# A change to a kernel

A Trainium2 kernel in raw Bass. Each change is traced through the code before it is run; then its result is given, and at the end why.

## The inputs

From the reference program:

~~~python
kernel_name = 'mk_prb_d2_jaxref_r8_318fe0'
~~~

The reference program's inputs, by name, type and shape:

~~~text
L0_attn_x: float32 [8, 256, 128]
L0_attn_gamma: float32 [1, 1, 128]
L0_attn_beta: float32 [1, 1, 128]
L0_attn_w_qkv: float32 [128, 384]
L0_attn_w_out: float32 [128, 128]
L0_attn_b_out: float32 [128]
L0_ffn_norm_scale: float32 [128]
L0_ffn_w_router: float32 [8, 128]
L0_ffn_w_up: float32 [8, 512, 128]
L0_ffn_w_down: float32 [8, 128, 256]
L1_attn_gamma: float32 [128]
L1_attn_w_q: float32 [128, 1024]
L1_attn_w_kv: float32 [128, 2048]
L1_attn_null_kv: float32 [16, 4, 64]
L1_attn_q_scale: float32 [64]
L1_attn_k_scale: float32 [64]
L1_attn_w_out: float32 [1024, 128]
L1_ffn_gate_w: float32 [8, 128]
L1_ffn_w13_weight: float32 [8, 512, 128]
L1_ffn_w2_weight: float32 [8, 128, 256]
~~~

## The kernel

This version passes the check below. Parts that the changes do not touch are left out, as marked.

~~~python
from contextlib import ExitStack
import numpy as np
import concourse.bass as bass
from concourse import mybir
F32 = mybir.dt.float32
F32R = mybir.dt.float32r
U32 = mybir.dt.uint32
ALU = mybir.AluOpType
ACT = mybir.ActivationFunctionType
AX = mybir.AxisListType
P = 128
B, S, D = 8, 256, 128
T = S // P
TILES = B * T
E = 8
HID = 256
HB = HID // P
H0, DH0 = 4, 32
H1, DH1 = 16, 64
HD1 = H1 * DH1
HP = H1 // 2
NULL = 2
KEYS = NULL + S
# ... lines 24 to 26 left out
HALF = 8
STEPS = T * HP
NS = B * STEPS
NULL_PARTS = (0, 32, 64)
NULL_ROWS = 96
FAR = 1e38
FMAX = float(np.finfo(np.float32).max)
# ... lines 34 to 40 stand in the diff
    return [float(np.float32(start * start ** i)) for i in range(H1)]
class Progress:
# ... lines 43 to 50 left out
def build(nc, x, w_small, w_up0, w_dn0, w_qk1, w_v1, w_out1, w_up1, w_dn1, null_k, null_v, consts, distance, out):
    ctx = ExitStack()
    with ctx:
        def sb(name, shape, dt=F32):
            return ctx.enter_context(nc.sbuf_tensor(name, shape, dt))
        def sem(name):
            return ctx.enter_context(nc.semaphore(name))
# ... lines 58 to 63 left out
        up_h = sb("up_h", [P, E, 2 * HID], F32R)
        up_l = sb("up_l", [P, E, 2 * HID], F32R)
        down = sb("down", [P, E, HB * D])
        wqk_h, wqk_l = (sb(f"wqk_{n}", [P, 2 * HD1], F32R) for n in "hl")
# ... lines 68 to 71 left out
        nk_ss = sb("nk_ss", [NULL * H1, 4])
        nvbd = sb("nvbd", [NULL_ROWS, T, HALF * DH1], F32R)
        qscale = sb("qscale", [P, 1])
        halves = sb("halves", [P, HALF])
        def cols(tile, table, name):
            at, n = table[name]
            return tile[:, at:at + n]
        ident, ones, head_mask, below, iota_neg, restart, tile_marks, slot_marks, lanes, tokens = (
            cols(cst, CONST, n) for n in ("ident", "ones", "head_mask", "below", "iota_neg", "restart", "tiles", "slots", "lanes", "tokens"))
        wq0, wk0, wv0 = (cols(small, SMALL, n) for n in ("wq0", "wk0", "wv0"))
        wout0, router0, router1 = (cols(small, SMALL, n) for n in ("wout0", "router0", "router1"))
        gamma0, beta0, rms_scale, gamma1 = (cols(small, SMALL, n) for n in ("gamma0", "beta0", "rms", "gamma1"))
# ... lines 84 to 102 left out
        both = sb("both", [P, E, TILES])
        rank = sb("rank", [P, E, TILES])
        before = sb("before", [P, 2 * E])
# ... lines 106 to 114 left out
        source = [sb(f"source{i}", [P, SLOTS], U32) for i in range(2)]
        past = sb("past", [1, SLOTS, E])
        slotf = sb("slotf", [1, SLOTS])
        slot_expert = [sb(f"slot_expert{i}", [1, SLOTS], U32) for i in range(2)]
        rho = sb("rho", [P, 2, TILES])
        share = sb("share", [P, 5, TILES])
        half_share = [sb(f"half_share{i}", [P, 2, TILES]) for i in range(2)]
# ... lines 122 to 147 left out
        qk = sb("qk", [P, 2, T, HD1])
        ss = sb("ss", [P, 2, T, H1])
        rn = sb("rn", [P, 2, T, H1])
        qkT = sb("qkT", [P, HP * (S + KEYS)])
# ... lines 152 to 154 left out
        th = [sb(f"th{i}", [P, HB * S]) for i in range(2)]
        mneg = sb("mneg", [P, T, H1])
        lsum = sb("lsum", [P, T, H1])
        rl = sb("rl", [P, T, H1])
        prb = [sb(f"prb{i}", [P, 2, KEYS]) for i in range(3)]
        prT_all = sb("prT_all", [P, 3 * 2 * S])
        prT = [prT_all[:, i * 2 * S:(i + 1) * 2 * S].rearrange("p (a n) -> p a n", a=2) for i in range(3)]
        pn3 = [sb(f"pn3_{i}", [P, NULL_ROWS]) for i in range(2)]
        pnT = sb("pnT", [NULL_ROWS, P], F32R)
# ... lines 164 to 185 stand in the diff
        def flat(t):
            return t[:].rearrange("p e n -> p (e n)")
        QUARTER = E * 2 * HID // 4
        def quarter(t, c):
            return flat(t)[:, c * QUARTER:(c + 1) * QUARTER]
        def raw_up(layer, c):
            if layer == 0:
                return bias[:].rearrange("p h n -> p (h n)")[:, c * QUARTER:(c + 1) * QUARTER]
            return moe_buf[:, c % 2 * QUARTER:(c % 2 + 1) * QUARTER]
        def two_banks(name):
            return ctx.enter_context(nc.psum_tensor(name, [P, 1024], F32))
        b_upA, b_upB, b_rest, b_last = two_banks("b_upA"), two_banks("b_upB"), two_banks("b_rest"), two_banks("b_last")
        b_gate, b_up = b_upA[:, 0:512], b_upA[:, 512:1024]
        b_sim = [b_upB[:, 0:512], b_upB[:, 512:1024]]
# ... lines 200 to 206 stand in the diff
        b_T1 = b_prT[:, S:2 * S]
        b_logit, b_count = b_y, b_prT
        pair_up = [b_upA, b_upB]
        pair_T = [b_pv, b_front]
        b_hidT, b_rows = b_prT, b_y
        x_in = [sem(f"x_in{g}") for g in range(B)]
        small_in, const_in, up0_in, dn0_in = (sem(n) for n in ("small_in", "const_in", "up0_in", "dn0_in"))
        wqk_in, wv_in, wout_in, dn1_in, null_in, dist_in = (sem(n) for n in ("wqk_in", "wv_in", "wout_in", "dn1_in", "null_in", "dist_in"))
        up1_in = [sem(f"up1_in{i}") for i in range(4)]
        half_set = sem("half_set")
        bias_set = sem("bias_set")
        qscale_set = sem("qscale_set")
        up_hi, up_lo = [sem(f"up_hi{i}") for i in range(2)], [sem(f"up_lo{i}") for i in range(2)]
        wqk_hi, wqk_lo = sem("wqk_hi"), sem("wqk_lo")
        null_dve, null_pool, null_pe = sem("null_dve"), sem("null_pool"), sem("null_pe")
        nv_in, nv_zero, nv_high, nv_set = (sem(n) for n in ("nv_in", "nv_zero", "nv_high", "nv_set"))
        row_stats, row_aggr, row_var, row_sd, row_r = (sem(n) for n in ("row_stats", "row_aggr", "row_var", "row_sd", "row_r"))
        z_set, z_turned, zT_set, xaT_set, logit_set, router0_set = (
            sem(n) for n in ("z_set", "z_turned", "zT_set", "xaT_set", "logit_set", "router0_set"))
        xf_set, keep_set, acc_set = sem("xf_set"), sem("keep_set"), sem("acc_set")
        counted, gap_exp = sem("counted"), sem("gap_exp")
        counted1, shift_exp = sem("counted1"), sem("shift_exp")
        kept = [sem(f"kept{i}") for i in range(2)]
        lane_hit, lanes_read, named_set = sem("lane_hit"), sem("lanes_read"), sem("named_set")
        bias_added = sem("bias_added")
# ... lines 232 to 239 left out
        mix_pe = {n: sem(f"mixpe_{n}") for n in ("qk", "vk", "ctx", "mix", "out")}
        mix_act = {n: sem(f"mixact_{n}") for n in ("kexp", "vk", "mix")}
        mix_dve = {n: sem(f"mixdve_{n}") for n in ("nkmax", "rksum", "qsT", "ctxT", "add")}
        pair_pe = {n: sem(f"pairpe_{n}") for n in ("turn", "up", "hidT", "down")}
        pair_act = {n: sem(f"pairact_{n}") for n in ("xh", "th", "hidT", "out")}
        pair_dve = {n: sem(f"pairdve_{n}") for n in ("xl", "ga", "hid")}
# ... lines 246 to 259 left out
        def unit_vectors(engine, n):
# ... lines 261 to 263 left out
            engine.tensor_tensor(part, part, norms.unsqueeze(2).to_broadcast([P, HALF, DH1]), ALU.mult).then_inc(unit, 1)
        def batch_at(s, late):
            b, off = divmod(s - late, STEPS)
# ... lines 267 to 269 left out
            return [m] if not off and 0 <= m < 8 * B else []
# ... lines 271 to 276 stand in the diff
        T1_AT = STEPS - 13
        TILE0 = 3 * STEPS - 1
        TILES1 = 2 * TILES + E - 1
        TILE_AT = [s for s in range(TILE0, NS) if s % STEPS < HP or s % 2][:TILES1]
# ... lines 281 to 286 left out
        def turned_back(s):
            return sum(at <= s for at in BACK_AT)
        def all_steps(*steps):
            for s in range(-STEPS, NS + 7):
                for step in steps:
                    step(s)
# ... lines 293 to 299 stand in the diff
        def ROUTED(name, layer=0):
            return routes[layer].sem, routes[layer].index[name]
        COUNT0 = (0, TILES * E)
# ... lines 303 to 309 stand in the diff
        def route_at(s):
# ... lines 311 to 315 left out
        def pair_th(s):
            return th[s % 2][:].rearrange("p (t n) -> p t n", t=2)
        def pair_half(s, which):
# ... lines 319 to 326 stand in the diff
            return slice(h * TILES // 2, (h + 1) * TILES // 2)
# ... lines 328 to 373 left out
        def _(pool):
            nc.gpsimd.memset(halves[:], -0.5).then_inc(half_set, 1)
# ... lines 376 to 378 left out
            for h in range(2):
                pool.wait_ge(row_r, 6 * h + 6)
# ... lines 381 to 389 stand in the diff
                nc.gpsimd.indirect_dma_start(out=room, out_offset=None, in_=normal_rows[layer],
                                             in_offset=bass.IndirectOffsetOnAxis(ap=source[layer][:, at:at + 1], axis=0)).then_inc(sem, 16)
            def pair_rows(s):
                if s >= 4:
                    pool.wait_ge(pair_pe["turn"], s - 3)
                for t in range(2):
# ... lines 396 to 410 stand in the diff
            nc.gpsimd.tensor_tensor(nvbd[low], raw_nv[low], nvbd[low].bitcast(F32), ALU.subtract).then_inc(nv_set, 1)
# ... lines 412 to 452 left out
                    row_roots(3)
# ... lines 454 to 460 stand in the diff
                    for i in range(4):
# ... lines 462 to 479 left out
                                .then_inc(rows_taken[b % 2], 16)
# ... lines 481 to 487 stand in the diff
            def turned(g):
                act.wait_ge(z_turned, g + 1)
                nc.scalar.activation(zT[:, g], turn_ring[g % 4][:, 0:S], ACT.Copy).then_inc(zT_set, 1)
            def attention_input(g):
# ... lines 492 to 499 stand in the diff
            nc.scalar.activation(share[:, 1], share[:, 0], ACT.Exp).then_inc(gap_exp, 1)
            act.wait_ge(keep_set, 3)
# ... lines 502 to 534 stand in the diff
            def split_qk(n):
                act.wait_ge(wqk_in, 16)
                c = slice(n * HD1, (n + 1) * HD1)
                nc.scalar.activation(wqk_h[:, c], raw_qk[:, c], ACT.Copy).then_inc(wqk_hi, 1)
            def null_values():
                act.wait_ge(nv_in, 48)
                act.wait_ge(nv_zero, 1)
# ... lines 542 to 551 stand in the diff
                    act.wait_ge(pair_pe["up"], s - 1)
                nc.scalar.activation(pair_h[s % 2][:], pair_T[s % 2][:, 0:2 * P], ACT.Copy).then_inc(pair_act["xh"], 1)
# ... lines 554 to 570 left out
            for s in range(PAIRS + 2):
# ... lines 572 to 577 left out
                if 1 <= s <= PAIRS:
# ... lines 579 to 581 left out
                if s == 5:
# ... lines 583 to 593 stand in the diff
                    if b >= 2:
                        act.wait_ge(pe_v, 4 * b - 4)
                    nc.scalar.activation(xaT[b % 2][:], b_T1, ACT.Copy, scale=gamma1).then_inc(act_xaT, 1)
# ... lines 597 to 649 left out
                    nc.scalar.activation(th[i % 2][:, 0:HID], b_gate[:, 0:HID], ACT.Tanh, scale=0.5).then_inc(tile_act["th"], 1)
# ... lines 651 to 686 left out
        def _(dve):
# ... lines 688 to 709 left out
            for g in range(B):
# ... lines 711 to 725 left out
                if g == 3:
                    dve.wait_ge(small_in, 16)
                    nc.vector.tensor_scalar(router0s[:], router0, rms_scale, None, ALU.mult).then_inc(router0_set, 1)
            dve.wait_ge(row_r, 12)
            nc.vector.tensor_tensor(ratio[:], ratio[:], rowr[:, 2], ALU.mult).then_inc(keep_set, 1)
# ... lines 731 to 736 stand in the diff
                return t.unsqueeze(1).to_broadcast([P, TILES, n])
# ... lines 738 to 761 left out
                nc.vector.tensor_tensor(both[:], by_expert(pick[0][:]), by_expert(pick[1][:]), ALU.add).then_inc(*f("both"))
# ... lines 763 to 767 left out
                nc.vector.tensor_copy(before[:], (b_count, b_gate)[layer][:, COUNT0[layer]:COUNT0[layer] + 2 * E]).then_inc(*f("before"))
# ... lines 769 to 792 left out
            def where(layer):
# ... lines 794 to 796 left out
                nc.vector.tensor_scalar(where_u[:, 0], flat_pos, P - 1, None, ALU.bitwise_and).then_inc(*f("lane"))
                nc.vector.tensor_scalar(where_u[:, 1], flat_pos, 7, None, ALU.logical_shift_right).then_inc(*f("tile"))
                dve.wait_ge(*ROUTED("tile", layer))
                nc.vector.tensor_copy(where_f[:], where_u[:]).then_inc(*f("where"))
            def mark_tiles(layer):
                dve.wait_ge(*ROUTED("where", layer))
                if layer:
                    dve.wait_ge(up_lo[1], 4)
                nc.vector.tensor_tensor(named, lanes[:, 0:SLOTS].unsqueeze(1).to_broadcast([P, 2 * TILES, SLOTS]),
# ... lines 806 to 814 stand in the diff
                dve.wait_ge(lanes_read, (layer + 1) * CHUNKS)
                nc.vector.tensor_copy(source[layer][:], b_source[layer]).then_inc(*routes[layer]("source"))
            def slots(layer):
                f = routes[layer]
                nc.vector.tensor_tensor(past[:], upto[0:1].unsqueeze(1).to_broadcast([1, SLOTS, E]),
                                        slot_marks[0:1].unsqueeze(2).to_broadcast([1, SLOTS, E]), ALU.is_le).then_inc(*f("past"))
                dve.wait_ge(*ROUTED("past", layer))
# ... lines 822 to 827 stand in the diff
                .then_inc(*routes[0]("lg"))
# ... lines 829 to 834 left out
            nc.vector.tensor_tensor(share[:, 0], best[:, 1], best[:, 0], ALU.subtract).then_inc(*routes[0]("gap"))
            ranks(0)
            bases(0)
            places(0)
# ... lines 839 to 864 stand in the diff
                    if g >= RING:
# ... lines 866 to 888 stand in the diff
                nc.vector.tensor_tensor(wqk_l[:, c], raw_qk[:, c], wqk_h[:, c].bitcast(F32), ALU.subtract).then_inc(wqk_lo, 1)
            def null_norms():
                dve.wait_ge(null_in, 16)
                nc.vector.tensor_tensor(nk_sq, nkw[:], nkw[:], ALU.mult).then_inc(null_dve, 1)
                dve.wait_ge(null_dve, 1)
                nc.vector.tensor_reduce(nk_ss[:, 0:2], nk_sq, AX.X, ALU.add).then_inc(null_dve, 1)
                dve.wait_ge(null_dve, 2)
                nc.vector.tensor_scalar(nk_ss[:, 0:2], nk_ss[:, 0:2], 1e-24, None, ALU.max).then_inc(null_dve, 1)
# ... lines 897 to 907 stand in the diff
                    dve.wait_ge(pair_pe["up"], s - 1)
                nc.vector.tensor_tensor(pair_l[s % 2][:], pair_T[s % 2][:, 0:2 * P], pair_h[s % 2][:].bitcast(F32), ALU.subtract)\
                    .then_inc(pair_dve["xl"], 1)
            def pair_act_on(s):
                dve.wait_ge(pair_act["th"], s + 1)
                nc.vector.scalar_tensor_tensor(out=pair_th(s), in0=pair_th(s), scalar=1.0, in1=pair_half(s, 1), op0=ALU.add, op1=ALU.mult)\
                    .then_inc(pair_dve["ga"], 1)
                dve.wait_ge(pair_dve["ga"], s + 1)
                nc.vector.tensor_tensor(pair_th(s), pair_half(s, 0), pair_th(s), ALU.mult).then_inc(pair_dve["hid"], 1)
            for s in range(2):
                pair_input(s)
            for s in range(PAIRS):
# ... lines 920 to 935 stand in the diff
                dve.wait_ge(rows_taken[b % 2], 16 * 2 * T * (b // 2 + 1))
                for c in [c for c in range(2) if c in parts]:
                    for t in range(T):
                        ins = nc.vector.scalar_tensor_tensor(out=mine[:, t], in0=taken_rows[b % 2][:, t, c],
                                                             scalar=half_share[0][:, c, T * b + t:T * b + t + 1], in1=mine[:, t],
                                                             op0=ALU.mult, op1=ALU.add)
# ... lines 942 to 1044 left out
                    nc.vector.tensor_tensor(share[:, 0], best[:, 0], best[:, 1], ALU.add).then_inc(*f("den"))
# ... lines 1046 to 1052 left out
            def route1(s):
                for r in route_at(s):
                    route1_part(r)
                if s == SOURCE0:
                    where(1)
                if s == SOURCE0 + 1:
                    mark_tiles(1)
# ... lines 1060 to 1067 stand in the diff
            def front(s):
                for b in batch_at(s, T1_AT + 1):
# ... lines 1070 to 1072 left out
                    nc.vector.tensor_tensor(xa_l[:], xaT[b % 2][:], xa_h[:].bitcast(F32), ALU.subtract).then_inc(dve_xa_l, 1)
# ... lines 1074 to 1091 left out
                    dve.wait_ge(tile_act["th"], i + 1)
# ... lines 1093 to 1095 left out
                    nc.vector.tensor_tensor(th[i % 2][:, 0:HID], b_gate[:, HID:2 * HID], th[i % 2][:, 0:HID], ALU.mult).then_inc(tile_dve["hid"], 1)
# ... lines 1097 to 1111 left out
            def scores(s):
# ... lines 1113 to 1156 left out
                for k in step_at(s, 1):
                    m, at = k // 4, k % 4 * 2 * NULL
# ... lines 1159 to 1164 left out
                    nc.vector.tensor_copy(copies.rearrange("p g (i c) -> p g i c", c=NULL),
                                          prb[k % 3][:, :, 0:NULL].unsqueeze(1).to_broadcast([P, 3, 2, NULL])).then_inc(dve_null, 1)
            def turned_outputs(s):
                for m in quad_at(s, 8):
                    dve.wait_ge(pe_oT, m + 1)
                    if m:
# ... lines 1171 to 1176 stand in the diff
                nc.vector.tensor_copy(kT[ch, :, 0:NULL], turned[ch, :, i]).then_inc(null_dve, 1)
            all_steps(scores, tile_parts, turned_outputs, rows, route1, last_rows, front, late_mixing)
        @block.tensor
        def _(pe):
# ... lines 1181 to 1184 left out
            def turn(g):
# ... lines 1186 to 1188 left out
                for t in range(T):
# ... lines 1190 to 1223 stand in the diff
                    for t in range(T):
                        nc.tensor.matmul(bk[:, t * P:(t + 1) * P], xaT_of(g)[:, t * P:(t + 1) * P], wv0, start=True, stop=True)
# ... lines 1226 to 1246 stand in the diff
            pe.wait_ge(*ROUTED("rank"))
# ... lines 1248 to 1265 stand in the diff
            pair_experts = {}
            def load_experts(s):
                if s < PAIRS:
                    pair_experts[s] = [pe.value_load(slot_expert[0][0:1, 2 * s + t:2 * s + t + 1], min_val=0, max_val=E - 1) for t in range(2)]
            def pair_ups(s):
                pe.wait_ge(pair_dve["xl"], s + 1)
                if s >= 2:
                    pe.wait_ge(pair_dve["hid"], s - 1)
                for t, e in enumerate(pair_experts[s]):
                    tok = slice(t * P, (t + 1) * P)
                    high = up_h[:, bass.ds(e, 1), :].rearrange("p e n -> p (e n)")
# ... lines 1277 to 1289 left out
            def pair_down(s):
                pe.wait_ge(pair_act["hidT"], s + 1)
                if s >= 1:
                    pe.wait_ge(pair_act["out"], s)
                for t, e in enumerate(pair_experts.pop(s)):
                    for a in range(HB):
                        ins = nc.tensor.matmul(b_rows[:, t * D:(t + 1) * D], hidT[s % 2][:, t * HB + a],
# ... lines 1297 to 1303 stand in the diff
            for s in range(2):
                pair_turn(s)
            for s in range(PAIRS + 2):
                if s < PAIRS:
                    pair_ups(s)
                if s + 2 < PAIRS:
                    pair_turn(s + 2)
                if s >= 2:
# ... lines 1312 to 1325 stand in the diff
            def project_v(ps, b, t, c):
# ... lines 1327 to 1386 left out
            def tile_parts(s):
# ... lines 1388 to 1398 left out
                    pe.wait_ge(tile_dve["hid"], i + 1)
# ... lines 1400 to 1404 left out
                for i in tile_at(s, 1):
                    if i == 0:
                        pe.wait_ge(up_lo[1], 4)
                    else:
                        pe.wait_ge(tile_dve["hid"], i)
# ... lines 1410 to 1412 left out
                    matmul3(b_gate, xf_h[:, mine], xf_l[:, mine], up_h[:, bass.ds(e, 1), :].rearrange("p e n -> p (e n)"),
                            up_l[:, bass.ds(e, 1), :].rearrange("p e n -> p (e n)")).then_inc(tile_pe["up"], 1)
# ... lines 1415 to 1421 stand in the diff
                    pe.wait_ge(rows_loaded[i % 4], PAIRS_LOADED + 16 * (i // 4 + 1))
# ... lines 1423 to 1453 left out
            def values(s):
                for k in step_at(s, 3):
# ... lines 1456 to 1461 left out
                    for i in range(2):
                        h = 2 * (p % HP) + i
                        at = (k % 4 * 2 + i) * DH1
# ... lines 1465 to 1513 left out
def table(widths):
    out, at = {}, 0
# ... lines 1516 to 1519 left out
SMALL, SMALL_COLS = table([("wq0", P), ("wk0", P), ("wv0", P), ("wout0", D), ("router0", E), ("router1", E), ("b_out", D),
                           ("gamma0", 1), ("beta0", 1), ("rms", 1), ("gamma1", 1), ("qs2", 1), ("ks2", 1)])
CONST, CONST_COLS = table([("ident", P), ("ones", P), ("head_mask", P), ("below", P), ("iota_neg", E), ("restart", P),
                           ("tiles", TILES), ("slots", SLOTS), ("lanes", P), ("tokens", 2 * TILES)])
def constants():
    c = np.zeros((P, CONST_COLS), np.float32)
    def put(name, a):
        at, n = CONST[name]
# ... lines 1528 to 1586 left out
~~~

## The check

Each version is built for the chip and then run in the instruction-level simulator with its race detector on. The run must end, and the outputs must be finite and agree with the reference within bounds. A version can fail by a data race, a semaphore race, a deadlock, NaN or inf, wrong values, a read of memory that it has not written, or a refusal by the build. The simulator fills memory that was never written with NaN and refuses most reads of bytes that still belong to an earlier tile.

## Change 1, to the kernel above

~~~diff
--- before.py
+++ after.py
@@ -34,7 +34,6 @@
 PAIRS = (2 * TILES + E) // 2
 SLOTS = 2 * PAIRS
 ROWS = SLOTS * P
-EARLY = 2
 RING = 6
 def slopes():
     start = 2.0 ** (-2.0 ** (-(np.log2(H1) - 3.0)))
@@ -164,22 +163,20 @@
         oT = sb("oT", [P, 4, P])
         x_all = qk[:, 0].rearrange("p t n -> p (t n)").rearrange("p (i d) -> p i d", d=D)
         z_all = qk[:, 1].rearrange("p t n -> p (t n)").rearrange("p (i d) -> p i d", d=D)
-        used_z = qk[:, 1].rearrange("p t n -> p (t n)")
         used_v = v[:].rearrange("p t n -> p (t n)")
-        def mix_room(g):
-            return used_z if g < EARLY else used_v
         def keT(g):
-            return mix_room(g)[:, g % 3 * S:(g % 3 + 1) * S]
+            return used_v[:, g % 3 * S:(g % 3 + 1) * S]
         def ctxT(g):
-            return mix_room(g)[:, 3 * S + g % 2 * P:3 * S + (g % 2 + 1) * P]
+            return used_v[:, 3 * S + g % 2 * P:3 * S + (g % 2 + 1) * P]
         def vk(g):
-            return mix_room(g)[:, 4 * S + g % 2 * 512:4 * S + (g % 2 + 1) * 512]
+            return used_v[:, 4 * S + g % 2 * 512:4 * S + (g % 2 + 1) * 512]
         def vk_parts(g):
             return vk(g).rearrange("p (a t c) -> p a t c", a=2, t=T)
         zT = qkT[:, 0:B * S].rearrange("p (b n) -> p b n", b=B)
         def xaT_of(g):
-            return qkT[:, (B + g) * S:(B + g + 1) * S] if g < EARLY else prT_all[:, (g - EARLY) * S:(g - EARLY + 1) * S]
+            return qkT[:, (B + g) * S:(B + g + 1) * S] if g < 2 else prT_all[:, (g - 2) * S:(g - 1) * S]
         named = moe_buf[:, 0:2 * TILES * SLOTS].rearrange("p (c t) -> p c t", t=SLOTS)
+        numbered = [wqk_l[:, 0:2 * TILES * SLOTS].rearrange("p (c t) -> p c t", t=SLOTS), named]
         raw_qk = v[:].rearrange("p t n -> p (t n)")
         dist = prb[0][:, 0]
         nk_sq = sq[0:NULL * H1, 0:2 * DH1].rearrange("p (a d) -> p a d", a=2)
@@ -200,7 +197,7 @@
         b_prT, b_y = b_rest[:, 0:512], b_rest[:, 512:1024]
         b_pv, b_front = b_last[:, 0:512], b_last[:, 512:1024]
         turn_ring = [b_gate, b_up, *b_sim]
-        mix_bank = [b_gate, b_up, b_gate, b_up, *b_sim, b_pv, b_y]
+        mix_bank = [b_gate, b_up, *b_sim, b_pv, b_y, b_gate, b_up]
         b_source = [b_prT[:, 64:64 + SLOTS], b_gate[:, 256:256 + SLOTS]]
         b_tile = b_y[:, 0:P]
         b_null, b_op = b_sim[0][0:NULL_ROWS, 3 * P:4 * P], b_sim[1][:, 3 * P:4 * P]
@@ -271,6 +268,8 @@
         def quad_at(s, late):
             m, off = divmod(s - late, 4)
             return [m] if not off and 0 <= m < 4 * B else []
+        def batch_in(g):
+            return [g] if 0 <= g < B else []
         def step_at(s, late):
             return [s - late] if 0 <= s - late < NS else []
         PROJ_AT, SUM_AT, ROOT_AT, UNIT_AT, TURN_AT, V_AT = -11, -10, -9, -8, -4, 2
@@ -293,7 +292,7 @@
         ON_DVE = (0, 3)
         FIRST = lambda n: [f"max{n}", f"hit{n}", f"named{n}", f"least{n}", f"pick{n}"]
         PLACES = ["both", "rank", "before", "fill", "ntile", "upto", "base", "first", "place", "own0", "own1", "posf0", "posf1", "pos",
-                  "lane", "tile", "where", "marked", "source", "past", "slotf", "slots"]
+                  "lane", "tile", "where", "marked", "past", "slotf", "slots", "source"]
         routes = [progress("route0", ["lg", *FIRST(0), "rest", *FIRST(1), "gap", *PLACES, "den", "w0", "w1", "share"]),
                   progress("route1", ["lg", "top", "shift", "sum", "rsum", "prob", "grp", *FIRST("g0"), "grest", *FIRST("g1"), "gmask", "masked",
                                       *FIRST(0), "rest", *FIRST(1), *PLACES, "den", "rden", "share"])]
@@ -303,7 +302,7 @@
         LOGITS_AT = [2, 6, 13, 15, 23, 24, 25, 26]
         SPLIT_AT = [20, 23, 26, 29]
         ROUTE0 = 2 * STEPS - 4
-        MIX_AHEAD, MIX_STEP = 5, -13
+        MIX_AHEAD, MIX_STEP = 6, -STEPS
         SOURCE0 = 2 * STEPS + 6
         CHUNK = 4
         CHUNKS = 2 * TILES // CHUNK
@@ -319,8 +318,10 @@
             return pair_up[s % 2][:].rearrange("p (t n) -> p t n", t=2)[:, :, which * HID:(which + 1) * HID]
         def token_names():
             return tokens.unsqueeze(2).to_broadcast([P, 2 * TILES, SLOTS])
-        def lane_room(q):
-            return th[q % 2][:].rearrange("p (c r) -> p c r", c=CHUNK)
+        LANE_RING = (4, 2)
+        def lane_room(layer, q):
+            room = th[q % 2][:] if layer else wqk_h[:, q % 4 * 512:(q % 4 + 1) * 512]
+            return room.rearrange("p (c r) -> p c r", c=CHUNK)
         def chunks_at(s):
             return [2 * (s - SOURCE0 - 2) + k for k in range(2) if 0 <= s - SOURCE0 - 2 < CHUNKS // 2]
         def half_tiles(h):
@@ -381,9 +382,10 @@
                 for i in range(TILES)[half_tiles(h)]:
                     ins = nc.gpsimd.tensor_scalar(xf_all[:, i], x_all[:, i], rowmv[:, i, 0:1], rowr[:, 2, i:i + 1], ALU.subtract, ALU.mult)
                 ins.then_inc(xf_set, 1)
-            pool.wait_ge(acc_set, 1)
-            pool.wait_ge(small_in, 16)
-            for at in range(0, TILES, 4):
+            def output_bias(at):
+                if at == 0:
+                    pool.wait_ge(acc_set, 1)
+                    pool.wait_ge(small_in, 16)
                 nc.gpsimd.tensor_tensor(acc_all[:, at:at + 4], acc_all[:, at:at + 4], b_out.unsqueeze(1).to_broadcast([P, 4, D]), ALU.add)\
                     .then_inc(bias_added, 1)
             def sorted_tile(layer, i, at, room, sem):
@@ -396,15 +398,18 @@
                     sorted_tile(0, s, 2 * s + t, rows_in[s % 4][:, t], rows_loaded[s % 4])
             pool.wait_ge(kept[0], 32)
             pool.wait_ge(*ROUTED("source"))
-            for s in range(4):
+            for s in range(PAIRS):
                 pair_rows(s)
-            pool.wait_ge(null_dve, 3)
-            pool.wait_ge(half_set, 1)
-            nc.gpsimd.tensor_tensor(nk_ss[:, 2:4], nk_ss[:, 0:2], halves[0:NULL * H1, 0:2], ALU.pow).then_inc(null_pool, 1)
-            for s in range(4, PAIRS):
-                pair_rows(s)
+                if 5 <= s < 9:
+                    output_bias(4 * (s - 5))
+                if s == 9:
+                    pool.wait_ge(null_dve, 3)
+                    pool.wait_ge(half_set, 1)
+                    nc.gpsimd.tensor_tensor(nk_ss[:, 2:4], nk_ss[:, 0:2], halves[0:NULL * H1, 0:2], ALU.pow).then_inc(null_pool, 1)
             for i in range(4):
                 pool.wait_ge(rows_loaded[i], PAIRS_LOADED)
+            pool.wait_ge(bias_added, 4)
+            pool.wait_ge(null_pool, 1)
             pool.wait_ge(nv_high, 3)
             pool.wait_ge(nv_in, 48)
             low = slice(NULL_PARTS[2], NULL_PARTS[2] + NULL * HALF)
@@ -454,7 +459,7 @@
             def tile_rows(s):
                 if s == SOURCE0 + 1:
                     pool.wait_ge(*ROUTED("marked", 1))
-                    nc.gpsimd.tensor_tensor(named, named, token_names(), ALU.mult).then_inc(named_set, 1)
+                    nc.gpsimd.tensor_tensor(numbered[1], named, token_names(), ALU.mult).then_inc(named_set, 1)
                 if s == SOURCE0 + 7:
                     pool.wait_ge(kept[1], 16 * B)
                     pool.wait_ge(*ROUTED("source", 1))
@@ -481,7 +486,7 @@
             all_steps(rows, tile_rows, take_tiles, front)
         @block.scalar
         def _(act):
-            for h in range(2):
+            def row_sds(h):
                 act.wait_ge(row_var, 3 * h + 3)
                 tiles = half_tiles(h)
                 nc.scalar.activation(rowsd[:, :, tiles], rowvar[:, :, tiles], ACT.Sqrt).then_inc(row_sd, 1)
@@ -492,8 +497,22 @@
                 act.wait_ge(small_in, 16)
                 act.wait_ge(zT_set, g + 1)
                 nc.scalar.activation(xaT_of(g), zT[:, g], ACT.Identity, bias=beta0, scale=gamma0).then_inc(xaT_set, 1)
-            for g in range(B):
+            def split_up(layer, c):
+                act.wait_ge(up1_in[c] if layer else up0_in, 16)
+                if layer:
+                    nc.scalar.activation(quarter(up_h, c), raw_up(1, c), ACT.Copy).then_inc(up_hi[1], 1)
+                else:
+                    nc.scalar.activation(quarter(up_h, c), raw_up(0, c), ACT.Copy, scale=rms_scale).then_inc(up_hi[0], 1)
+            row_sds(0)
+            for g in range(B // 2):
                 turned(g)
+            row_sds(1)
+            for c in range(2):
+                split_up(0, c)
+            for g in range(B // 2, B):
+                turned(g)
+            for c in range(2, 4):
+                split_up(0, c)
             for g in range(B):
                 attention_input(g)
             act.wait_ge(*ROUTED("gap"))
@@ -502,33 +521,27 @@
             for i in range(TILES):
                 ins = nc.scalar.activation(acc_all[:, i], x_all[:, i], ACT.Identity, bias=keep[:, 1, i:i + 1], scale=keep[:, 0, i:i + 1])
             ins.then_inc(acc_set, 1)
-            def split_up(layer, c):
-                act.wait_ge(up1_in[c] if layer else up0_in, 16)
-                if layer:
-                    nc.scalar.activation(quarter(up_h, c), raw_up(1, c), ACT.Copy).then_inc(up_hi[1], 1)
-                else:
-                    nc.scalar.activation(quarter(up_h, c), raw_up(0, c), ACT.Copy, scale=rms_scale).then_inc(up_hi[0], 1)
             def biases(heads):
                 act.wait_ge(dist_in, 16)
                 act.wait_ge(up_lo[0], 4)
                 for h in heads:
                     nc.scalar.activation(bias[:, h], dist, ACT.Copy, scale=slopes()[h]).then_inc(bias_set, 1)
-            def mixing(tick, batches):
-                for g in [g for g in batches if g == tick - 1]:
+            def mixing(tick):
+                for g in batch_in(tick - 1):
                     act.wait_ge(mix_pe["vk"], g + 1)
                     if g >= 2:
                         act.wait_ge(mix_pe["ctx"], g - 1)
                     nc.scalar.activation(vk(g), mix_bank[g], ACT.Copy).then_inc(mix_act["vk"], 1)
-                for g in [g for g in batches if g == tick - 3]:
+                for g in batch_in(tick - 3):
                     act.wait_ge(mix_pe["mix"], g + 1)
                     if g >= 2:
                         act.wait_ge(mix_pe["out"], g - 1)
                     nc.scalar.activation(mix[g % 2][:], mix_bank[g][:, P:P + D], ACT.Copy).then_inc(mix_act["mix"], 1)
-                for g in [g for g in batches if g == tick]:
+                for g in batch_in(tick):
                     act.wait_ge(mix_dve["nkmax"], g + 1)
                     if g >= 3:
                         act.wait_ge(mix_pe["vk"], g - 2)
-                    if g == EARLY:
+                    if g == 0:
                         act.wait_ge(wqk_lo, 2)
                     nc.scalar.activation(keT(g), mix_bank[g][:, S:2 * S], ACT.Exp, bias=nkmax[:, g:g + 1], accum_out=ksum[:, 0, g:g + 1])\
                         .then_inc(mix_act["kexp"], 1)
@@ -542,10 +555,6 @@
                 for row in NULL_PARTS:
                     rows = slice(row, row + NULL * HALF)
                     nc.scalar.activation(nvbd[rows], raw_nv[rows], ACT.Copy).then_inc(nv_high, 1)
-            for tick in range(EARLY + 5):
-                mixing(tick, range(EARLY))
-                if tick < 4:
-                    split_up(0, tick)
             def pair_input(s):
                 act.wait_ge(pair_pe["turn"], s + 1)
                 if s >= 2:
@@ -583,11 +592,13 @@
                     null_values()
                 if 6 <= s < 14:
                     biases(range(2 * (s - 6), 2 * (s - 5)))
-            for tick in range(EARLY, EARLY + MIX_AHEAD):
-                mixing(tick, range(EARLY, B))
+                if s >= PAIRS:
+                    mixing(s - PAIRS)
+            for tick in range(2, MIX_AHEAD):
+                mixing(tick)
             def late_mixing(s):
-                if MIX_STEP <= s < MIX_STEP + B + 5 - EARLY - MIX_AHEAD:
-                    mixing(EARLY + MIX_AHEAD + s - MIX_STEP, range(EARLY, B))
+                if MIX_STEP <= s < MIX_STEP + B + 5 - MIX_AHEAD:
+                    mixing(MIX_AHEAD + s - MIX_STEP)
             def attention_rows(s):
                 for b in batch_at(s, T1_AT):
                     act.wait_ge(pe_T1, b + 1)
@@ -731,6 +742,14 @@
             nc.vector.tensor_scalar(keep[:, 0], rowr[:, 0], 2.0, 1.0, ALU.mult, ALU.add).then_inc(keep_set, 1)
             nc.vector.scalar_tensor_tensor(out=keep[:, 1], in0=rowr[:, 0], scalar=-2.0, in1=rowmv[:, :, 0], op0=ALU.mult, op1=ALU.mult)\
                 .then_inc(keep_set, 1)
+            def split_up(layer, c):
+                dve.wait_ge(up_hi[layer], c + 1)
+                raw, high = raw_up(layer, c), quarter(up_h, c).bitcast(F32)
+                if layer:
+                    nc.vector.tensor_tensor(quarter(up_l, c), raw, high, ALU.subtract).then_inc(up_lo[1], 1)
+                else:
+                    nc.vector.scalar_tensor_tensor(out=quarter(up_l, c), in0=raw, scalar=rms_scale, in1=high, op0=ALU.mult, op1=ALU.subtract)\
+                        .then_inc(up_lo[0], 1)
             def along(t, n):
                 return t.unsqueeze(2).to_broadcast([P, TILES, n])
             def over_tiles(t, n=E):
@@ -806,9 +825,9 @@
                                         where_f[:, 1].unsqueeze(2).to_broadcast([P, 2 * TILES, SLOTS]), ALU.is_equal).then_inc(*routes[layer]("marked"))
             def lane_chunk(layer, q):
                 dve.wait_ge(*ROUTED("where", layer))
-                if q >= 2 or layer:
-                    dve.wait_ge(lanes_read, layer * CHUNKS + q - 1)
-                nc.vector.tensor_tensor(lane_room(q), lanes.unsqueeze(1).to_broadcast([P, CHUNK, P]),
+                if q >= LANE_RING[layer]:
+                    dve.wait_ge(lanes_read, layer * CHUNKS + q - LANE_RING[layer] + 1)
+                nc.vector.tensor_tensor(lane_room(layer, q), lanes.unsqueeze(1).to_broadcast([P, CHUNK, P]),
                                         where_f[:, 0, CHUNK * q:CHUNK * q + CHUNK].unsqueeze(2).to_broadcast([P, CHUNK, P]), ALU.is_equal)\
                     .then_inc(lane_hit, 1)
             def sources(layer):
@@ -822,6 +841,8 @@
                 nc.vector.tensor_reduce(slotf[:], past[:], AX.X, ALU.add).then_inc(*f("slotf"))
                 dve.wait_ge(*ROUTED("slotf", layer))
                 nc.vector.tensor_scalar(slot_expert[layer][:], slotf[:], float(E - 1), None, ALU.min).then_inc(*f("slots"))
+            for c in range(2):
+                split_up(0, c)
             dve.wait_ge(logit_set, B)
             dve.wait_ge(keep_set, 1)
             nc.vector.tensor_tensor(lg[:], b_logit[:, 0:TILES * E].rearrange("p (i e) -> p i e", e=E), along(ratio[:], E), ALU.mult)\
@@ -839,26 +860,27 @@
             where(0)
             mark_tiles(0)
             dve.wait_ge(*ROUTED("marked"))
-            nc.vector.tensor_tensor(named, named, token_names(), ALU.mult).then_inc(named_set, 1)
+            nc.vector.tensor_tensor(numbered[0], named, token_names(), ALU.mult).then_inc(named_set, 1)
             for q in range(CHUNKS):
                 lane_chunk(0, q)
+            slots(0)
             sources(0)
-            slots(0)
-            dve.wait_ge(gap_exp, 1)
-            nc.vector.tensor_scalar(share[:, 2], share[:, 1], 1.0, None, ALU.add).then_inc(*routes[0]("den"))
-            dve.wait_ge(*ROUTED("den"))
-            nc.vector.reciprocal(share[:, 3], share[:, 2]).then_inc(*routes[0]("w0"))
-            dve.wait_ge(*ROUTED("w0"))
-            nc.vector.tensor_tensor(share[:, 4], share[:, 3], share[:, 1], ALU.mult).then_inc(*routes[0]("w1"))
-            dve.wait_ge(*ROUTED("w1"))
-            nc.vector.tensor_scalar(half_share[0][:], share[:, 3:5], 0.5, None, ALU.mult).then_inc(*routes[0]("share"))
-            def mixing(tick, batches):
-                for g in [g for g in batches if g == tick - 3]:
+            def shares():
+                dve.wait_ge(gap_exp, 1)
+                nc.vector.tensor_scalar(share[:, 2], share[:, 1], 1.0, None, ALU.add).then_inc(*routes[0]("den"))
+                dve.wait_ge(*ROUTED("den"))
+                nc.vector.reciprocal(share[:, 3], share[:, 2]).then_inc(*routes[0]("w0"))
+                dve.wait_ge(*ROUTED("w0"))
+                nc.vector.tensor_tensor(share[:, 4], share[:, 3], share[:, 1], ALU.mult).then_inc(*routes[0]("w1"))
+                dve.wait_ge(*ROUTED("w1"))
+                nc.vector.tensor_scalar(half_share[0][:], share[:, 3:5], 0.5, None, ALU.mult).then_inc(*routes[0]("share"))
+            def mixing(tick):
+                for g in batch_in(tick - 3):
                     dve.wait_ge(mix_pe["ctx"], g + 1)
                     if g >= 2:
                         dve.wait_ge(mix_pe["mix"], g - 1)
                     nc.vector.tensor_tensor(ctxT(g), mix_bank[g][:, 0:P], head_mask, ALU.mult).then_inc(mix_dve["ctxT"], 1)
-                for g in [g for g in batches if g == tick - 1]:
+                for g in batch_in(tick - 1):
                     dve.wait_ge(mix_act["kexp"], g + 1)
                     nc.vector.reciprocal(ksum[:, 1, g:g + 1], ksum[:, 0, g:g + 1]).then_inc(mix_dve["rksum"], 1)
                     dve.wait_ge(mix_dve["rksum"], g + 1)
@@ -866,23 +888,15 @@
                         dve.wait_ge(mix_pe["out"], g - RING + 1)
                     nc.vector.tensor_scalar(qsT[g % RING], mix_bank[g][:, 0:S], ksum[:, 1, g:g + 1], float(DH0) ** -0.5, ALU.mult, ALU.mult)\
                         .then_inc(mix_dve["qsT"], 1)
-                for g in [g for g in batches if g == tick - 5]:
+                for g in batch_in(tick - 5):
                     dve.wait_ge(mix_pe["out"], g + 1)
                     dve.wait_ge(bias_added, T * g // 4 + 1)
                     mine = acc_all[:, T * g:T * g + T].rearrange("p t d -> p (t d)")
                     nc.vector.tensor_tensor(mine, mix_bank[g][:, S:2 * S], mine, ALU.add).then_inc(mix_dve["add"], 1)
-                for g in [g for g in batches if g == tick]:
+                for g in batch_in(tick):
                     dve.wait_ge(mix_pe["qk"], g + 1)
                     nc.vector.tensor_reduce(nkmax[:, g:g + 1], mix_bank[g][:, S:2 * S], AX.X, ALU.max, negate=True)\
                         .then_inc(mix_dve["nkmax"], 1)
-            def split_up(layer, c):
-                dve.wait_ge(up_hi[layer], c + 1)
-                raw, high = raw_up(layer, c), quarter(up_h, c).bitcast(F32)
-                if layer:
-                    nc.vector.tensor_tensor(quarter(up_l, c), raw, high, ALU.subtract).then_inc(up_lo[1], 1)
-                else:
-                    nc.vector.scalar_tensor_tensor(out=quarter(up_l, c), in0=raw, scalar=rms_scale, in1=high, op0=ALU.mult, op1=ALU.subtract)\
-                        .then_inc(up_lo[0], 1)
             def split_qk(n):
                 c = slice(n * HD1, (n + 1) * HD1)
                 dve.wait_ge(wqk_hi, n + 1)
@@ -897,11 +911,8 @@
                 nc.vector.tensor_tensor(qscale[:], qs2, ks2, ALU.mult).then_inc(qscale_set, 1)
                 dve.wait_ge(qscale_set, 1)
                 nc.vector.tensor_scalar(qscale[:], qscale[:], -SIM_SCALE, None, ALU.mult).then_inc(qscale_set, 1)
-            for tick in range(EARLY + 5):
-                mixing(tick, range(EARLY))
-                if 1 <= tick < 5:
-                    split_up(0, tick - 1)
-            null_norms()
+            for c in range(2, 4):
+                split_up(0, c)
             def pair_input(s):
                 dve.wait_ge(pair_act["xh"], s + 1)
                 if s >= 2:
@@ -920,16 +931,20 @@
                 pair_act_on(s)
                 if s + 2 < PAIRS:
                     pair_input(s + 2)
+                if s == 1:
+                    null_norms()
+                if s == 2:
+                    shares()
                 if s in (3, 5):
                     split_qk(s // 2 - 1)
-                if s == 6:
+                if s == 12:
                     dve.wait_ge(null_pool, 1)
                     nc.vector.tensor_scalar(nkw[:], nkw[:], nk_ss[:, 2:3], None, ALU.mult).then_inc(null_dve, 1)
-            for tick in range(EARLY, EARLY + MIX_AHEAD):
-                mixing(tick, range(EARLY, B))
+            for tick in range(MIX_AHEAD):
+                mixing(tick)
             def late_mixing(s):
-                if MIX_STEP <= s < MIX_STEP + B + 5 - EARLY - MIX_AHEAD:
-                    mixing(EARLY + MIX_AHEAD + s - MIX_STEP, range(EARLY, B))
+                if MIX_STEP <= s < MIX_STEP + B + 5 - MIX_AHEAD:
+                    mixing(MIX_AHEAD + s - MIX_STEP)
             def x1(b, parts=range(3)):
                 mine = acc_all[:, T * b:T * b + T]
                 dve.wait_ge(mix_dve["add"], b + 1)
@@ -1060,8 +1075,8 @@
                 for q in chunks_at(s):
                     lane_chunk(1, q)
                 if s == SOURCE0 + 6:
+                    slots(1)
                     sources(1)
-                    slots(1)
                     route1_part(15)
                 if s - 1 in SPLIT_AT:
                     split_up(1, SPLIT_AT.index(s - 1))
@@ -1171,6 +1186,7 @@
                         dve.wait_ge(pe_op, m)
                     nc.vector.tensor_copy(oT[:].rearrange("p a q -> p (a q)"), b_y).then_inc(dve_oT, 1)
             dve.wait_ge(null_pe, 1)
+            dve.wait_ge(mix_pe["vk"], 2)
             turned = b_prT[:, 0:NULL * H1].rearrange("p (h i j) -> p h i j", i=2, j=NULL)
             for i in range(2):
                 ch = slice(i * DH1, (i + 1) * DH1)
@@ -1190,34 +1206,48 @@
                     ins = nc.tensor.transpose(turn_ring[g % 4][:, t * P:(t + 1) * P], z_all[:, T * g + t], ident)
                 ins.then_inc(z_turned, 1)
             def logits(g):
+                if g == 0:
+                    pe.wait_ge(router0_set, 1)
                 pe.wait_ge(zT_set, g + 1)
                 for t in range(T):
                     i = T * g + t
                     ins = nc.tensor.matmul(b_logit[:, i * E:(i + 1) * E], zT[:, g, t * P:(t + 1) * P], router0s[:], start=True, stop=True)
                 ins.then_inc(logit_set, 1)
             pe.wait_ge(const_in, 16)
-            pe.wait_ge(router0_set, 1)
             for g in range(B + 2):
                 if g < B:
                     turn(g)
                 if g >= 2:
                     logits(g - 2)
-            def mixing(tick, batches):
-                for g in [g for g in batches if g == tick - 2]:
+            def mixing(tick):
+                for g in batch_in(tick):
+                    pe.wait_ge(xaT_set, g + 1)
+                    if g < 2:
+                        pe.wait_ge(pair_dve["hid"], PAIRS - 1)
+                    elif g < 5:
+                        pe.wait_ge(pair_dve["hid"], PAIRS)
+                    elif g == 5:
+                        pe.wait_ge(pair_act["out"], PAIRS)
+                    else:
+                        pe.wait_ge(mix_dve["add"], g - 5)
+                    bk = mix_bank[g]
+                    nc.tensor.matmul(bk[:, 0:S], wq0, xaT_of(g), start=True, stop=True)
+                    nc.tensor.matmul(bk[:, S:2 * S], wk0, xaT_of(g), start=True, stop=True).then_inc(mix_pe["qk"], 1)
+                for g in batch_in(tick - 2):
                     pe.wait_ge(mix_act["vk"], g + 1)
                     for t in range(T):
                         ins = nc.tensor.matmul(mix_bank[g][:, 0:P], vk_parts(g)[:, 0, t], vk_parts(g)[:, 1, t], start=(t == 0), stop=(t == T - 1))
                     ins.then_inc(mix_pe["ctx"], 1)
-                for g in [g for g in batches if g == tick - 3]:
+                for g in batch_in(tick - 3):
                     pe.wait_ge(mix_dve["ctxT"], g + 1)
                     nc.tensor.matmul(mix_bank[g][:, P:P + D], ctxT(g), wout0, start=True, stop=True).then_inc(mix_pe["mix"], 1)
-                for g in [g for g in batches if g == tick - 4]:
+                for g in batch_in(tick - 4):
                     pe.wait_ge(mix_act["mix"], g + 1)
                     for t in range(T):
                         ins = nc.tensor.matmul(mix_bank[g][:, S + t * D:S + (t + 1) * D], qsT[g % RING][:, t * P:(t + 1) * P], mix[g % 2][:],
                                                start=True, stop=True)
                     ins.then_inc(mix_pe["out"], 1)
-                for g in [g for g in batches if g == tick - 1]:
+                for g in batch_in(tick - 1):
                     bk = mix_bank[g]
                     pe.wait_ge(mix_dve["qsT"], g + 1)
                     pe.wait_ge(mix_act["kexp"], g + 1)
@@ -1226,21 +1256,13 @@
                     for t in range(T):
                         ins = nc.tensor.transpose(bk[:, S + t * P:S + (t + 1) * P], keT(g)[:, t * P:(t + 1) * P], ident)
                     ins.then_inc(mix_pe["vk"], 1)
-                for g in [g for g in batches if g == tick]:
-                    pe.wait_ge(xaT_set, g + 1)
-                    if g == EARLY:
-                        pe.wait_ge(pair_dve["hid"], PAIRS)
-                        pe.wait_ge(pair_act["out"], PAIRS)
-                    bk = mix_bank[g]
-                    nc.tensor.matmul(bk[:, 0:S], wq0, xaT_of(g), start=True, stop=True)
-                    nc.tensor.matmul(bk[:, S:2 * S], wk0, xaT_of(g), start=True, stop=True).then_inc(mix_pe["qk"], 1)
             def sources(layer, q):
                 pe.wait_ge(lane_hit, layer * CHUNKS + q + 1)
                 if q == 0:
                     pe.wait_ge(named_set, layer + 1)
                 for c in range(CHUNK):
                     k = CHUNK * q + c
-                    ins = nc.tensor.matmul(b_source[layer], lane_room(q)[:, c], named[:, k], start=(k == 0), stop=(k == 2 * TILES - 1),
+                    ins = nc.tensor.matmul(b_source[layer], lane_room(layer, q)[:, c], numbered[layer][:, k], start=(k == 0), stop=(k == 2 * TILES - 1),
                                            skip_group_check=True)
                 ins.then_inc(lanes_read, 1)
             pe.wait_ge(zT_set, B)
@@ -1248,18 +1270,13 @@
             ends = rank[:, :, TILES - 1]
             nc.tensor.matmul(b_count[:, 0:E], below, ends, start=True, stop=True)
             nc.tensor.matmul(b_count[:, E:2 * E], ones, ends, start=True, stop=True).then_inc(counted, 1)
-            mixing(0, range(EARLY))
             pe.wait_ge(*ROUTED("before"))
             for q in range(CHUNKS):
                 sources(0, q)
-            for tick in range(1, EARLY + 4):
-                mixing(tick, range(EARLY))
             def pair_turn(s):
                 pe.wait_ge(rows_loaded[s % 4], 32 * (s // 4 + 1))
                 if s >= 2:
                     pe.wait_ge(pair_dve["xl"], s - 1)
-                else:
-                    pe.wait_ge(mix_dve["add"], EARLY)
                 for t in range(2):
                     ins = nc.tensor.transpose(pair_T[s % 2][:, t * P:(t + 1) * P], rows_in[s % 4][:, t], ident)
                 ins.then_inc(pair_pe["turn"], 1)
@@ -1297,7 +1314,7 @@
                                                down[:, bass.ds(e, 1), a * D:(a + 1) * D].rearrange("p e n -> p (e n)"),
                                                start=(a == 0), stop=(a == HB - 1), skip_group_check=True)
                 ins.then_inc(pair_pe["down"], 1)
-            pe.wait_ge(*ROUTED("slots"))
+            pe.wait_ge(*ROUTED("source"))
             load_experts(0)
             pe.wait_ge(up_lo[0], 4)
             pe.wait_ge(dn0_in, 16)
@@ -1312,14 +1329,16 @@
                     pair_down(s - 2)
                 if 1 <= s <= PAIRS:
                     pair_hidden(s - 1)
+                if s >= PAIRS:
+                    mixing(s - PAIRS)
             pe.wait_ge(null_dve, 4)
             nc.tensor.transpose(b_prT[:, 0:NULL * H1], nkw[:].rearrange("p a d -> p (a d)"), ident[0:NULL * H1, 0:NULL * H1])\
                 .then_inc(null_pe, 1)
-            for tick in range(EARLY, EARLY + MIX_AHEAD):
-                mixing(tick, range(EARLY, B))
+            for tick in range(2, MIX_AHEAD):
+                mixing(tick)
             def late_mixing(s):
-                if MIX_STEP <= s < MIX_STEP + B + 5 - EARLY - MIX_AHEAD:
-                    mixing(EARLY + MIX_AHEAD + s - MIX_STEP, range(EARLY, B))
+                if MIX_STEP <= s < MIX_STEP + B + 5 - MIX_AHEAD:
+                    mixing(MIX_AHEAD + s - MIX_STEP)
             def project_qk(ps, t, c):
                 tok = slice(t * P, (t + 1) * P)
                 return matmul3(ps, xa_h[:, tok], xa_l[:, tok], wqk_h[:, c:c + 512], wqk_l[:, c:c + 512])
@@ -1415,7 +1434,7 @@
                     load_expert(i + 1)
                 for i in tile_at(s, 0):
                     if i == 0:
-                        pe.wait_ge(*ROUTED("slots", 1))
+                        pe.wait_ge(*ROUTED("source", 1))
                         load_expert(0)
                     else:
                         pe.wait_ge(tile_dve["xl"], i)
~~~

### Trace

1. Hunks, in order.
 - EARLY and used_z go. keT, ctxT and vk live only in `v`; xaT_of keeps its addresses.
 - `numbered` puts layer 0's names in wqk_l.
 - mix_bank becomes gate, up, sim0, sim1, pv, y, gate, up; batch_in is new.
 - PLACES puts "source" last. MIX_AHEAD is 6, MIX_STEP is -16.
 - lane_room(0) is a ring of four in wqk_h.
 - Pool: output_bias and the null pow move into the pair loop, with two waits after it.
 - Act: row_sds and split_up interleave with turned; mixing starts at s >= PAIRS.
 - DVE: split_up, slots, shares, null_norms and the nkw scaling move; a wait on mix_pe["vk"] 2 is added.
 - PE: the router0_set wait moves, qk comes first in a tick, pair_turn loses a wait, experts wait for "source".

2. Does Act's `split_up(0, 0)` read rms_scale before small arrives? It waits only for up0_in, and attention_input's `small_in` now comes later. PE order is turn(2), logits(0) with `pe.wait_ge(router0_set, 1)`, then turn(3). DVE raises router0_set after `dve.wait_ge(small_in, 16)`. Act has passed turned(3), so z_turned >= 4, before split_up. The read is ordered through DVE and PE. DVE's own split_up follows its small_in wait at g == 3.

3. Can row_sds(1) after turned(3) deadlock? Act now needs z 0..3 before the second square root. If DVE waited for row_sd 2 before making z_set 1, it would hang. DVE lines 688 to 709 and 711 to 725 are left out. The half-wise counts (`row_var, 3 * h + 3`, `row_r, 6 * h + 6`) leave room for half-wise production; the rest is unseen. PE's moved router wait needs DVE to reach g == 3, which no printed PE step blocks.

4. Layer 0 naming. numbered[0] has 32*40 = 1280 columns of 2048. named is marked, DVE waits "marked", multiplies into wqk_l and raises named_set; PE waits for it at q = 0. Lane rooms are 4*512 = 2048 columns. At q = 4 DVE waits for lanes_read 1, which is room 0's read; at q = 7 for 4, room 3's. Layer 1: q = 0 and 1 have no `lanes_read` wait, as no lane chunk of layer 0 lies in th; q = 2 waits for 8+1 = 9, chunk 0 of layer 1. The last pair's reads of th lie behind hidT, out and the mixing by step 40.

5. Who overwrites wqk_h and wqk_l? DVE split_qk at pair 3 follows sources(0), which waits for lanes_read 8. Act's split_qk call is in left-out lines of its pair loop; any call after an Act pair_input is behind PE's turn, and PE issued all sources earlier and completes matmuls in order. Both matmul operands are now F32R and are written as F32R. Is a token number up to about 2047 kept exactly? It needs 11 significant bits; the Trainium skill does not give the float32r mantissa. One nonzero term per output means that summation adds no error. This remains a small doubt.

6. Route counts. DVE issues past, slotf, slots, then source, matching PLACES. den..share follow in shares() at s == 2, after source. Layer 1 also runs slots(1), then sources(1). PE waits for "source", which implies slot_expert is written and that DVE has read b_source out of b_prT before hidT uses that bank. The removed `mix_dve["add"], EARLY` wait guarded banks of early mixing that no longer exists. b_upA and b_upB were the turn ring, and PE waited for zT_set B.

7. Mixing banks, PAIRS = 20. qk(0) and qk(1) use b_upA, last used by pair 18: hid >= 19 covers it. g = 2, 3 use b_upB, last used by pair 19: hid >= 20. g = 4 uses b_pv, pair_T[0]; hid 20 lies after the last xl, which itself follows xh. g = 5 uses b_y: out >= 20. g = 6 waits for add 1 and g = 7 for add 2, the last reads of gate by batch 0 and of up by batch 1.

8. Deadlock over ticks. Tick 0: PE qk(0), DVE nkmax(0), Act kexp(0); Act reaches it at s = 20 after hidT(19), which needs PE's pair_hidden(19), issued before mixing(0). Tick 1: PE qk(1), then vk(0), which waits for qsT 1 and kexp 1; DVE does qsT(0), then nkmax(1); Act vk(0), then kexp(1). PE's pair_down(19) precedes mixing(1) and needs hidT 20, already issued by Act. Tick 5: PE qk(5), ctx(3), mix(2), out(1), vk(4); DVE add(0) needs out 1, from tick 4. Tick 6: qk(6) needs add 1, from DVE tick 5. Tick 7: add(1) comes at DVE tick 6. Tick 12 adds batch 7. No cycle appears.

9. Storage in `v`. raw_qk occupies v; kexp(0), the first writer, waits for wqk_lo 2, and wqk_lo follows wqk_hi, so both readers are done. keT(3) reuses slot 0 after vk 1; vk(2) waits for ctx 1; ctxT(2) for mix 1. xaT 0 and 1 now live in qkT through the pairs; the null key copies into kT wait for vk 2, which is behind qk 2 on PE. Other qkT writers in the pair phase are not printed.

10. Pool. output_bias at s = 5 waits for acc_set, which Act raises before its pair loop, so no cycle. At s = 9 null_dve 3 comes from DVE's s = 1. DVE's wait for null_pool at s = 12 needs only pool's s = 9, whose turn 6 precedes it. PE's null_dve 4 follows. The null transpose into b_prT follows pair_down(19), hence hidT 20.

11. Late mixing runs at s = -16..-10; gate and up are now released by add(6) at -11 and add(7) at -10. Do projections at PROJ_AT = -11 use these banks? Their banks stand in left-out lines. The other mix banks are released no later than before. x1(b) waits for add b+1, and batch 0's add is issued at tick 5, so the first rows do not stall.

12. Weighing: no fault follows from printed lines. The riskiest new access is Act's early rms_scale read, closed by `pe.wait_ge(router0_set, 1)` ahead of turn(3). Remaining doubts are the hidden z production (a hang), the banks of the first projections (a race) and float32r names (wrong values). The forecast is that it passes.

Verdict before the run: it passes the check (chance of passing: 70 in 100).

### Result

The version passed the check. It also gave the right result on a Trainium2 chip.

## Why change 1 passed

A near version failed with a data race:

~~~text
RaceCondition: Serialization hazard (Pool instruction with Q7 core 4 reading SBUF partitions 64-79 then Pool instruction with Q7 core 0 reading SBUF partitions 64-79): the earlier instruction is Pool instruction #47 and engine Pool is only synchronized with Pool instructions through #25 when the current instruction issues; two Q7 cores both reading, or both writing, the same 16 SBUF partitions at the same time can corrupt data and hang the Pool engine (seen on trn2 hardware). Make the Pool engine wait for the earlier instruction's completion before it issues the current one.
Earlier instruction:
[cut]
~~~

From that version to this one:

~~~diff
--- before.py
+++ after.py
@@ -303,5 +303,5 @@
         SPLIT_AT = [20, 23, 26, 29]
         ROUTE0 = 2 * STEPS - 4
-        MIX_AHEAD, MIX_STEP = 5, -STEPS
+        MIX_AHEAD, MIX_STEP = 6, -STEPS
         SOURCE0 = 2 * STEPS + 6
         CHUNK = 4
@@ -409,4 +409,6 @@
             for i in range(4):
                 pool.wait_ge(rows_loaded[i], PAIRS_LOADED)
+            pool.wait_ge(bias_added, 4)
+            pool.wait_ge(null_pool, 1)
             pool.wait_ge(nv_high, 3)
             pool.wait_ge(nv_in, 48)
~~~

The risky place is Pool's compute instruction after its pair loop: `nc.gpsimd.tensor_tensor(nvbd[low], raw_nv[low], nvbd[low].bitcast(F32), ALU.subtract)`. `low` starts at `NULL_PARTS[2]` = 64 and spans 16 rows, so its core 0 reads partitions 64-79. `output_bias` reads all 128 partitions from start 0, so its core 4 reads the same 64-79. The rule comes from the message: two Q7 cores must not read, or write, the same 16 partitions at once. The Trainium skill's GPSIMD page adds that consecutive Pool instructions are no barrier between cores.

The change moves the four bias adds into pairs 5 to 8. The later `rows_loaded`, `nv_high` and `nv_in` waits do not show that those adds completed. The near version had only these and failed; the detail of #47 is cut, but the count fits the fourth `output_bias` add: if #25 is the last `xf_all` instruction, the 18 gathers of pairs 0 to 8 and the four adds follow it, 22 in all, which is 47 less 25. `pool.wait_ge(bias_added, 4)` closes it: each add increments on completion, and there are four.

`pool.wait_ge(null_pool, 1)` guards no such pair of its own: the `pow` starts at 0 on 32 rows, cores 0 and 1, and shares no partitions with the subtract. It is issued after the four adds, though, and the message counts Pool instructions in order ("through #25"), so a wait on it may cover them as well. The 5 to 6 in `MIX_AHEAD` touches no Pool instruction printed. Neither line's removal alone was run. The old kernel also ran bias adds before the subtract without a `bias_added` wait on Pool, but its `pow` followed them after pair 3 and DVE waited for `null_pool` at `s == 6`; the later `xl` and `turn` counts carried that back to Pool by `pair_rows(15)`, before the subtract. With the `pow` at 9 and DVE's wait at 12, the same chain would reach Pool only at pair 21, past the last pair, 19.

The trace in hindsight. Steps 6 to 8, on the bank waits and the tick order, carried the forecast, and their recounts hold. Step 10 looked at the decisive place only for cycles: "so no cycle". It never asked which Q7 cores the bias adds and the `nvbd[low]` subtract put on partitions 64-79, and the two waits appear only in step 1 as "two waits after it". The riskiest access named in step 12, the `rms_scale` read, is not the one the near version broke. Steps 3, 5, 9 and 11 leaned partly on left-out lines. The pass settles in the simulator the doubts on hidden z production, first projections and token names; the chip's right result agrees.

To carry over. When Pool compute is moved closer to a Pool instruction whose operand starts at another partition, map each instruction's Q7 cores from its own start partition, and look for a Pool wait on the earlier one's completion semaphore wherever different cores meet on 16 partitions.
